# A change to a kernel

A Trainium2 kernel in raw Bass. Each change is traced through the code before it is run; then its result is given, and at the end why.

## The inputs

From the reference program:

~~~python
kernel_name = 'mk_sandwich_d1_jaxref_r4_36eee2'
~~~

The reference program's inputs, by name, type and shape:

~~~text
L0_attn_x: float32 [4, 1024, 512]
L0_attn_w_qkv: float32 [1536, 512]
L0_attn_b_qkv: float32 [1536]
L0_attn_w_out: float32 [512, 512]
L0_attn_b_out: float32 [512]
L0_ffn_gate_w: float32 [512, 1536]
L0_ffn_up_w: float32 [512, 1536]
L0_ffn_down_w: float32 [1536, 512]
L0_ffn_gate_scale: float32 [1536]
L0_ffn_up_scale: float32 [1536]
L0_ffn_down_scale: float32 [512]
~~~

## The kernel

This version passes the check below. Parts that the changes do not touch are left out, as marked.

~~~python
from contextlib import ExitStack
import numpy as np
import concourse.bass as bass
from concourse import mybir
F32 = mybir.dt.float32
F16 = mybir.dt.float16
U32 = mybir.dt.uint32
ALU = mybir.AluOpType
ACT = mybir.ActivationFunctionType
AX = mybir.AxisListType
P = 128
D = 512
KT = D // P
I = 1536
# ... lines 15 to 18 left out
TOK = 256
T = TOK // P
# ... lines 21 to 27 left out
STATE_SHIFT = 17
def sandwich(nc, x, w_qkv_t, b_qk, b_v, w_out_t, b_out, gate_w, up_w, down_w, gate_s, up_s, down_s,
# ... lines 30 to 33 left out
    x_u = x.rearrange("(n t p) d -> n p t d", t=T, p=P)
    out_u = out.rearrange("(n t p) d -> n t p d", t=T, p=P)
    with ExitStack() as ctx:
        def sb(name, shape, dt=F32):
            return ctx.enter_context(nc.sbuf_tensor(name, shape, dt))
        def sem(name):
            return ctx.enter_context(nc.semaphore(name))
        dram_qk = nc.dram_tensor("dram_qk", [units, 2, 2, KT, P, TOK], F16, kind="Internal").ap()
        dram_kd = nc.dram_tensor("dram_kd", [units, 2, KT, P, TOK], F16, kind="Internal").ap()
        dram_v = nc.dram_tensor("dram_v", [units, T, P, 2 * D], F16, kind="Internal").ap()
        w_pool = sb("w_pool", [P, KT * 3 * D])
        w_halves = w_pool[:, :].bitcast(F16).rearrange("p (s k n) -> p s k n", s=2, k=KT)
        wqkv_hi, wqkv_lo = w_halves[:, 0], w_halves[:, 1]
        h_hl = w_pool[:, 0:3072].bitcast(F16).rearrange("p (s k t) -> p s k t", s=2, k=IT)
# ... lines 48 to 50 left out
        wout_hl = sb("wout_hl", [P, 2, KT, D], F16)
        gate_q = sb("gate_q", [P, KT, I], F16)
        up_q = sb("up_q", [P, KT, I], F16)
        down_q = sb("down_q", [P, IT, D], F16)
        mask = sb("mask", [P, H, P])
# ... lines 56 to 62 stand in the diff
        gs_t = sb("gs_t", [P, IT])
        us_t = sb("us_t", [P, IT])
        small = sb("small", [P, 64])
        row_max = sb("row_max", [P, 12])
        row_sum = sb("row_sum", [P, 4])
        eps_t = sb("eps_t", [P, 2, T])
        qk_hl = sb("qk_hl", [P, 2, 2 * KT, TOK], F16)
        q32 = sb("q32", [P, 2, 2, TOK])
        kd32 = sb("kd32", [P, KT, TOK])
        kd_hl = sb("kd_hl", [P, 2, KT, TOK], F16)
        v32 = sb("v32", [P, T, D])
        vv = sb("vv", [P, T, 2 * D], F16)
        att_pool = sb("att_pool", [P, KT * 3 * D])
        f_pool = sb("f_pool", [P, 8192])
        pr_hl = att_pool[:, 4096:KT * 3 * D].bitcast(F16).rearrange("p (s h c) -> p s h c", s=2, h=H)
        w_stage = att_pool[:, :].rearrange("p (k n) -> p k n", k=KT)
        stacks = [half.bitcast(F16).rearrange("p (s h t) -> p s h t", s=2, h=H)
                  for half in (att_pool[:, 0:4096], f_pool[:, 0:4096])]
        kt_0 = sb("kt_0", [P, T, 2, D], F16)
        vva_0 = sb("vva_0", [P, T, 2 * D], F16)
        kt = [kt_0[:, :], f_pool[:, 4096:5120].bitcast(F16).rearrange("p (t s d) -> p t s d", t=T, s=2)]
        vva = [vva_0[:, :], f_pool[:, 5120:6144].bitcast(F16).rearrange("p (t c) -> p t c", t=T)]
        x1_hl = f_pool[:, 6144:8192].bitcast(F16).rearrange("p (u s k t) -> p u s k t", u=2, s=2, k=KT)
        f_stage = [f_pool[:, n * I:(n + 1) * I] for n in range(3)]
        f_magic = [f_pool[:, n * I:(n + 1) * I] for n in (3, 4)]
        qn_pool = sb("qn_pool", [P, 2 * KT * TOK])
        qn = qn_pool[:, :].bitcast(F16).rearrange("p (u s k t) -> p u s k t", u=2, s=2, k=KT)
        wout_stage = qn_pool[:, :].rearrange("p (k d) -> p k d", k=KT)
        state = sb("state", [P, KT, DH])
        state_d = sb("state_d", [P, KT, DH])
# ... lines 93 to 98 stand in the diff
        o_scale = sb("o_scale", [P, 2, 5, T])
        xr = sb("xr", [P, 3, T, D])
        y32 = sb("y32", [P, T, D])
        hl_1 = sb("hl_1", [P, T, 2, D], F16)
# ... lines 103 to 105 left out
        bank = [ctx.enter_context(nc.psum_tensor(f"bank{n}", [P, D], F32)) for n in range(6)]
        att = ctx.enter_context(nc.psum_tensor("att", [P, 2 * D], F32))
        b_gate, b_up = bank[0], bank[1]
        b_t = [bank[2][:, :], bank[3][:, :]]
        b_s = [bank[4], bank[5]]
        b_y = [att[:, 0:D], att[:, D:2 * D]]
        w_in = [sem(f"w_in{k}") for k in range(KT)]
        eye_in = sem("eye_in")
        bias_in, tab_in, scl_in, wout_in, decay_in = (
            sem("bias_in"), sem("tab_in"), sem("scl_in"), sem("wout_in"), sem("decay_in"))
        f_in = [sem(f"f_in{n}") for n in range(3)]
        chain = sem("chain")
        w_max, w_max_all = sem("w_max"), sem("w_max_all")
        w_hi_d, w_lo_d, w_scale_d = sem("w_hi_d"), sem("w_lo_d"), sem("w_scale_d")
        row_max_d, row_sum_d, row_sum_mm, root_d, norms_d = (
            sem("row_max_d"), sem("row_sum_d"), sem("row_sum_mm"), sem("root_d"), sem("norms_d"))
        f_magic_d, f_sum_d, f_q_d = sem("f_magic_d"), sem("f_sum_d"), sem("f_q_d")
        wout_max, wout_max_all, wout_scale_d = sem("wout_max"), sem("wout_max_all"), sem("wout_scale_d")
# ... lines 124 to 129 stand in the diff
        q_in = [sem("q_in0"), sem("q_in1")]
        xr_in = [sem(f"xr_in{n}") for n in range(3)]
        x_turned = [sem("x_turned0"), sem("x_turned1")]
# ... lines 133 to 136 left out
        qk_mm, v_mm, score_mm, carry_mm, state_mm, att_mm = (
            sem("qk_mm"), sem("v_mm"), sem("score_mm"), sem("carry_mm"), sem("state_mm"), sem("att_mm"))
        out_mm, gate_mm, up_mm, down_mm = sem("out_mm"), sem("gate_mm"), sem("up_mm"), sem("down_mm")
        x_hi_d, x_lo_d = sem("x_hi_d"), sem("x_lo_d")
# ... lines 141 to 153 left out
        bn_d = [sem(f"bn_d{n}") for n in range(4)]
        mv_d = [sem(f"mv_d{n}") for n in range(4)]
        ve_d = [sem(f"ve_d{n}") for n in range(4)]
# ... lines 157 to 163 stand in the diff
                engine.wait_ge(done, count)
        def piece_in(n):
            w, k = (gate_w, up_w, down_w)[n // 4], n % 4
# ... lines 167 to 169 left out
        def stage_for(n):
            return f_stage[n % 3] if n < 8 else f_stage[n % 3].rearrange("p (c n) -> p c n", n=D)
# ... lines 172 to 177 left out
        def x_src(n):
            return xr[:, n % 2]
        def x_half(n):
            if n % 2:
                return hl_1[:, :]
            return p32[:, :].rearrange("p t d -> p (t d)").bitcast(F16).rearrange("p (t s d) -> p t s d", t=T, s=2)
        x_odd = xr[:, 2].rearrange("p t d -> p (t d)").bitcast(F16).rearrange("p (s k t) -> p s k t", s=2, k=KT)
# ... lines 185 to 188 left out
        def qk_bank(n, i):
            if n < LEAD:
                return (b_t + b_y)[i]
            return (b_gate, b_up)[i % 2][:, :]
# ... lines 193 to 198 left out
        def by_head(half):
            return half.rearrange("p (h c) -> p h c", h=HG)
# ... lines 201 to 204 left out
        def third(w, part, half):
            return w[:, 2 * half:2 * half + 2, part * D:(part + 1) * D]
        def strip(j):
            return slice(DH * j, DH * (j + 1))
# ... lines 209 to 217 left out
            return n - n // chunks
        block = ctx.enter_context(nc.Block())
        @block.sync
# ... lines 221 to 226 stand in the diff
            def turn_x(n):
                for t in range(T):
                    sp.wait_ge(x_lo_d, 2 * n + t + 1)
                    if t == 0:
                        at_least(sp, v_mm, 2 * (n - 1))
                    sp.dma_start_transpose(turned(x_mov(n).rearrange("p s k t -> p (s k) t"), t),
                                           x_half(n)[:, t].rearrange("p s d -> p (s d)")
# ... lines 234 to 241 left out
            def turn_x1(u):
                for t in range(T):
                    sp.wait_ge(x1_lo_d, 2 * u + t + 1)
                    if t == 0:
                        at_least(sp, up_mm, 6 * (u - 1))
# ... lines 247 to 267 left out
            def may_load(s):
# ... lines 269 to 273 left out
                else:
                    sp.wait_ge(wout_lo_d, 1)
                    sp.wait_ge(*((f_q_d, 12) if s else (w_lo_d, 6)))
# ... lines 277 to 305 left out
            def load_xr(s):
# ... lines 307 to 312 left out
                sp.dma_start(xr[:, s % 3], x_u[s]).then_inc(xr_in[s % 3], 16)
# ... lines 314 to 316 left out
            def load_piece(n):
                at_least(sp, f_q_d, n - 2)
                sp.dma_start(stage_for(n), piece_in(n)).then_inc(f_in[n % 3], 16)
            def ahead(k):
                if k + 3 < units:
                    load_x(k + 3)
# ... lines 323 to 330 left out
                spill_kd(k)
                if k == 0:
# ... lines 333 to 339 stand in the diff
            turn_x(0)
            sp.dma_start(decay_k[:, :], decay_k_c).then_inc(decay_in, 16)
            for n in range(3):
                load_piece(n)
            load_x(2)
# ... lines 345 to 351 left out
            for s in range(units + 2):
                n, u, v = s + LEAD, s - 1, s - 2
                attends = s < units
# ... lines 355 to 364 left out
                if attends:
# ... lines 366 to 372 left out
                if attends:
# ... lines 374 to 379 left out
        def _(act):
            def w_hi(dst, src):
                nc.scalar.activation(dst, src, ACT.Copy, scale=small[:, 11:12]).then_inc(w_hi_d, 1)
# ... lines 383 to 405 stand in the diff
                nc.scalar.copy(qk_hl[:, 0, 2 * i:2 * i + 2].rearrange("p k t -> p (k t)"),
                               q32[:, i].rearrange("p k t -> p (k t)")).then_inc(q_hi_d, 1)
            def k_hi(n, i):
                act.wait_ge(qk_mm, 4 * n + i + 1)
                at_least(act, k_spilled, 32 * n)
                for j in range(2):
                    o = 2 * i + j
                    ins = nc.scalar.activation(qk_hl[:, 0, o], qk_bank(n, i)[:, j * TOK:(j + 1) * TOK],
                                               ACT.Identity, bias=bqk[:, o:o + 1])
                ins.then_inc(k_hi_d, 1)
            def kd_hi(n):
                at_least(act, kd_spilled, 32 * n)
                for i in range(2):
                    act.wait_ge(kd_d, 2 * n + i + 1)
                    nc.scalar.copy(kd_hl[:, 0, 2 * i:2 * i + 2].rearrange("p k t -> p (k t)"),
                                   kd32[:, 2 * i:2 * i + 2].rearrange("p k t -> p (k t)")).then_inc(kd_hi_d, 1)
            def v_hi(n):
                for t in range(T):
                    act.wait_ge(v_d, 2 * n + t + 1)
                    at_least(act, v_spilled[t], 16 * n)
                    nc.scalar.copy(vv[:, t].rearrange("p (h s d) -> p h s d", h=H, s=2)[:, :, 0],
                                   v32[:, t].rearrange("p (h d) -> p h d", h=H)).then_inc(v_hi_d, 1)
            def probs_hi(s, c, half):
                if c and half == 0:
                    act.wait_ge(att_mm, 2 * s + 1)
                for g in range(2 * half, 2 * half + 2):
                    act.wait_ge(p_d, 8 * s + 4 * c + g + 1)
                    nc.scalar.copy(pr_hl[:, 0, heads(g)], by_head(p32[:, g % 2])).then_inc(p_hi_d, 1)
            def state_hi(s, c):
# ... lines 435 to 442 left out
                for j in range(HG):
                    ins = nc.scalar.activation(state_hl[strip(j), 0, :, strip(j)], state[strip(j)], ACT.Copy,
                                               scale=2.0 ** -STATE_SHIFT)
# ... lines 446 to 455 left out
            def y_normalise(u, t):
                act.wait_ge(rs_d[LN_Y], 2 * u + t + 1)
                normalised(LN_Y, y32[:, t], y32[:, t], t).then_inc(nrm_d[LN_Y], 1)
            def x1_hi(u, t):
                act.wait_ge(rs_d[LN_X1], 2 * u + t + 1)
                if t == 0:
                    act.wait_ge(o_turned, 32 * (u + 1))
                normalised(LN_X1, y32[:, t], xr[:, u % 3, t], t).then_inc(nrm_d[LN_X1], 1)
                normalised(LN_X1, hl_1[:, t, 0], xr[:, u % 3, t], t).then_inc(x1_hi_d, 1)
            def y2_normalise(v, t):
                act.wait_ge(rs_d[LN_Y2], 2 * v + t + 1)
                normalised(LN_Y2, y2[:, t], y2[:, t], t).then_inc(nrm_d[LN_Y2], 1)
            def silu(v, i):
                act.wait_ge(gate_mm, 6 * v + i + 1)
                if i:
                    act.wait_ge(h_d, 6 * v + i)
                for j in range(2):
                    ins = nc.scalar.activation(sil[:, j], b_gate[:, j * TOK:(j + 1) * TOK], ACT.Silu,
                                               scale=gs_t[:, 2 * i + j:2 * i + j + 1])
                ins.then_inc(silu_d, 1)
            def h_hi(v, i):
                act.wait_ge(h_d, 6 * v + i + 1)
                nc.scalar.copy(h_hl[:, 0, 2 * i:2 * i + 2].rearrange("p k t -> p (k t)"),
# ... lines 479 to 498 stand in the diff
                q_hi(k, 0)
                q_hi(k, 1)
                k_hi(k, 2)
                if k + 2 < units:
                    x_normalise(k + 2)
                k_hi(k, 3)
                if k + 2 < units:
                    x_hi(k + 2)
                kd_hi(k)
                if k == 4:
                    act.wait_ge(wout_scale_d, 1)
                    nc.scalar.activation(wout_hl[:, 0], wout_stage, ACT.Copy, scale=small[:, 18:19]
# ... lines 511 to 513 left out
            def early(s):
# ... lines 515 to 517 left out
                probs_hi(s, 0, 0)
                state_hi(s, 0)
                q_hi(n, 0)
                probs_hi(s, 0, 1)
# ... lines 522 to 527 left out
                probs_hi(s, 1, 0)
# ... lines 529 to 532 left out
                probs_hi(s, 1, 1)
# ... lines 534 to 537 left out
            def slot(s):
                n, u, v = s + LEAD, s - 1, s - 2
                attends, projects = s < units, u < units
                if attends:
                    probs_hi(s, 0, 0)
# ... lines 543 to 554 stand in the diff
                silu(v, 2)
                if projects:
                    y_normalise(u, 1)
                h_hi(v, 2)
                silu(v, 3)
                if attends:
                    probs_hi(s, 1, 0)
                if projects:
                    x1_hi(u, 0)
                h_hi(v, 3)
                if attends:
                    probs_hi(s, 1, 1)
                silu(v, 4)
                if projects:
                    x1_hi(u, 1)
                h_hi(v, 4)
                silu(v, 5)
                if attends:
                    state_hi(s, 1)
                h_hi(v, 5)
                if attends:
# ... lines 576 to 584 left out
        def _(pe):
            def sum_rows():
                pe.wait_ge(eps_d, 3)
                pe.wait_ge(row_sum_d, 1)
                nc.tensor.matmul(b_gate[:, 0:4], ones, row_sum[:, :], start=True, stop=True).then_inc(row_sum_mm, 1)
# ... lines 590 to 596 stand in the diff
                pe.wait_ge(wout_max, 1)
# ... lines 598 to 606 stand in the diff
                    pe.wait_ge(q_d, 2 * n + i - 1)
                elif n == LEAD:
                    pe.wait_ge(norms_d, 2)
                    pe.wait_ge(wout_scale_d, 1)
                else:
                    pe.wait_ge(v_d, 2 * (n - 1) + i + 1)
# ... lines 613 to 620 stand in the diff
                                                   x_mov(n)[:, b, k], start=(k == 0 and q == 0),
                                                   stop=(k == KT - 1 and q == 2))
# ... lines 623 to 629 stand in the diff
                    pe.wait_ge(k_lo_d, 2 * n + t + 1)
                for k in range(KT):
                    for q, (a, b) in enumerate(((0, 0), (0, 1), (1, 0))):
                        ins = nc.tensor.matmul(v_bank(n, t), x_mov(n)[:, b, k, t * P:(t + 1) * P],
                                               (wqkv_hi, wqkv_lo)[a][:, k, 2 * D:3 * D],
                                               start=(k == 0 and q == 0), stop=(k == KT - 1 and q == 2))
                ins.then_inc(v_mm, 1)
            def scores(s, c, half):
                if c == 0 and half == 0:
# ... lines 639 to 641 left out
                for g in range(2 * half, 2 * half + 2):
                    at_least(pe, p_d, 8 * s + 4 * c + g - 1)
                    for j in range(HG):
                        ins = nc.tensor.matmul(b_s[g % 2][:, j * P:(j + 1) * P],
# ... lines 646 to 700 left out
            def gate_up(v, i):
# ... lines 702 to 709 left out
                for w, b, done in ((gate_q, b_gate, gate_mm), (up_q, b_up, up_mm)):
# ... lines 711 to 715 left out
                    for j in range(2):
                        o = 2 * i + j
                        for k in range(KT):
                            for part in range(2):
                                ins = nc.tensor.matmul(b[:, j * TOK:(j + 1) * TOK], w[:, k, o * P:(o + 1) * P],
                                                       x1_hl[:, v % 2, part, k], start=(k == 0 and part == 0),
                                                       stop=(k == KT - 1 and part == 1))
                    ins.then_inc(done, 1)
            def down(v, t, first, last):
                for k in range(first, last):
# ... lines 726 to 735 left out
                    for part in range(2):
                        ins = nc.tensor.matmul((b_gate, b_up)[t][:, :], h_hl[:, part, k, t * P:(t + 1) * P],
                                               down_q[:, k], start=(k == 0 and part == 0),
                                               stop=(k == IT - 1 and part == 1))
# ... lines 740 to 749 stand in the diff
                    sum_rows()
                project_v(k, 0)
                project_v(k, 1)
            def early(s):
# ... lines 754 to 756 left out
                project_qk(n, 0)
                scores(s, 0, 1)
                project_qk(n, 1)
# ... lines 760 to 762 left out
                project_qk(n, 2)
                attend(s, 0)
                scores(s, 1, 0)
                project_qk(n, 3)
# ... lines 767 to 771 left out
            def slot(s):
                u, v = s - 1, s - 2
                attends, projects = s < units, u < units
# ... lines 775 to 785 left out
                if attends:
# ... lines 787 to 789 left out
                if attends:
                    scores(s, 1, 1)
                gate_up(v, 4)
                if attends:
                    carry_and_state(s, 1)
                gate_up(v, 5)
                if attends:
# ... lines 797 to 799 left out
                        for t in range(T):
                            down(v, t, first, last)
# ... lines 802 to 808 stand in the diff
                if s < 2:
                    early(s)
# ... lines 811 to 813 left out
        def _(pool):
            def inverse_std(ln, val, cols):
                nc.gpsimd.tensor_tensor(rstd[:, ln, 2, cols], mv[:, ln, cols, 1], eps_t[:, 0, cols],
                                        ALU.add).then_inc(ve_d[ln], 1)
                pool.wait_ge(ve_d[ln], val)
                nc.gpsimd.tensor_tensor(rstd[:, ln, 0, cols], rstd[:, ln, 2, cols], eps_t[:, 1, cols],
                                        ALU.pow).then_inc(pow_d[ln], 1)
                pool.wait_ge(pow_d[ln], val)
                for t in range(T)[cols]:
                    ins = nc.gpsimd.tensor_scalar(rstd[:, ln, 1, t:t + 1], mv[:, ln, t, 0:1], -1.0,
                                                  rstd[:, ln, 0, t:t + 1], ALU.mult, ALU.mult)
                ins.then_inc(rs_d[ln], 1)
# ... lines 826 to 832 stand in the diff
                inverse_std(ln, 2 * u + t + 1, slice(t, t + 1))
            def x_lo(n):
                for t in range(T):
                    pool.wait_ge(x_hi_d, 2 * n + t + 1)
                    nc.gpsimd.tensor_tensor(x_half(n)[:, t, 1], x_src(n)[:, t], x_half(n)[:, t, 0], ALU.subtract
# ... lines 838 to 866 left out
            def probs_lo(s, c, half):
                for g in range(2 * half, 2 * half + 2):
                    pool.wait_ge(p_hi_d, 8 * s + 4 * c + g + 1)
                    nc.gpsimd.tensor_tensor(pr_hl[:, 1, heads(g)], by_head(p32[:, g % 2]),
                                            pr_hl[:, 0, heads(g)], ALU.subtract).then_inc(p_lo_d, 1)
            def residual(u, t):
                pool.wait_ge(nrm_d[LN_Y], 2 * u + t + 1)
# ... lines 874 to 878 left out
            def h_lo(v, i):
                pool.wait_ge(h_hi_d, 6 * v + i + 1)
                nc.gpsimd.tensor_tensor(h_hl[:, 1, 2 * i:2 * i + 2].rearrange("p k t -> p (k t)"), h32[:, i % 2],
                                        h_hl[:, 0, 2 * i:2 * i + 2].rearrange("p k t -> p (k t)"),
                                        ALU.subtract).then_inc(h_lo_d, 1)
            def final(v, t):
                pool.wait_ge(nrm_d[LN_Y2], 2 * v + t + 1)
                nc.gpsimd.tensor_tensor(y2[:, t], xr[:, v % 3, t], y2[:, t], ALU.add).then_inc(fin_d, 1)
            nc.gpsimd.memset(eps_t[:, 0, :], EPS).then_inc(eps_d, 1)
            nc.gpsimd.memset(eps_t[:, 1, :], -0.5).then_inc(eps_d, 1)
# ... lines 889 to 895 stand in the diff
            def ahead(k):
                if k + 2 < units:
                    inverse_std_x(k + 2)
# ... lines 899 to 905 left out
                if k == 12:
                    pool.wait_ge(norms_d, 2)
                    nc.gpsimd.tensor_tensor(small[:, 51:52], small[:, 50:51], eps_t[:, 1, 0:1], ALU.pow
# ... lines 909 to 911 left out
            pool.wait_ge(tab_in, 16 * N_TAB)
            pool.wait_ge(row_sum_mm, 1)
            def early(s):
# ... lines 915 to 929 left out
                probs_lo(s, 1, 0)
# ... lines 931 to 935 left out
                probs_lo(s, 1, 1)
                kd_lo(n)
                v_lo(n)
            def slot(s):
                n, u, v = s + LEAD, s - 1, s - 2
                attends, projects = s < units, u < units
                if attends:
# ... lines 943 to 955 stand in the diff
                    inverse_std_of(LN_Y, u, 1)
                    residual(u, 0)
                    residual(u, 1)
                h_lo(v, 2)
                if projects:
                    inverse_std_of(LN_X1, u, 0)
                if attends:
                    state_decay(s, 1)
                    probs_lo(s, 1, 0)
# ... lines 965 to 967 left out
                h_lo(v, 3)
                if attends:
                    probs_lo(s, 1, 1)
                if projects:
                    x1_lo(u, 1)
                h_lo(v, 4)
                h_lo(v, 5)
# ... lines 975 to 984 left out
        def _(dve):
            links = [0]
            def link(ins):
                links[0] += 1
                ins.then_inc(chain, 1)
                dve.wait_ge(chain, links[0])
            def col(a, n=1):
                return small[:, a:a + n]
            def power_of_two(dst, src, low, high):
# ... lines 994 to 1010 stand in the diff
                link(nc.vector.tensor_reduce(col(6), b_gate[:, 0:P], AX.X, ALU.max))
                power_of_two(col(9), col(6), 2.0 ** -30, 2.0 ** 35)
# ... lines 1013 to 1024 stand in the diff
            def w_lo(n, lo, hi, src):
                dve.wait_ge(w_hi_d, n + 1)
                nc.vector.scalar_tensor_tensor(out=lo, in0=src, scalar=col(11), in1=hi, op0=ALU.mult,
                                               op1=ALU.subtract).then_inc(w_lo_d, 1)
# ... lines 1029 to 1034 stand in the diff
                nc.vector.tensor_scalar(buf, buf, E4M3_TINY, E4M3_MAGIC, ALU.max, ALU.mult).then_inc(f_magic_d, 1)
            def rounded_sum(n):
                dve.wait_ge(f_magic_d, n + 1)
                nc.vector.tensor_tensor(f_stage[n % 3], f_stage[n % 3], f_magic[n % 2], ALU.add).then_inc(f_sum_d, 1)
            def rounded(n):
                dve.wait_ge(f_sum_d, n + 1)
                nc.vector.tensor_tensor(piece_out(n), f_stage[n % 3], f_magic[n % 2], ALU.subtract
                                        ).then_inc(f_q_d, 1)
            def limits():
                dve.wait_ge(wout_in, 32)
                dve.wait_ge(scl_in, 16 * N_SCL)
                nc.vector.tensor_reduce(col(21), gs_t[:, :], AX.X, ALU.max, apply_absolute_value=True)
                nc.vector.tensor_reduce(col(22), us_t[:, :], AX.X, ALU.max, apply_absolute_value=True)
                nc.vector.tensor_reduce(col(20), wout_stage.rearrange("p k n -> p (k n)"), AX.X, ALU.max,
                                        apply_absolute_value=True).then_inc(wout_max, 1)
            def scale_wout():
                dve.wait_ge(wout_max_all, 1)
                link(nc.vector.tensor_reduce(col(36, 3), b_up[:, 0:3 * P].rearrange("p (n q) -> p n q", n=3), AX.X,
                                             ALU.max))
                power_of_two(col(16), col(36), 2.0 ** -60, 2.0 ** 100)
                link(nc.vector.tensor_scalar(col(17), col(16), 2.0 ** -13, None, ALU.mult))
# ... lines 1056 to 1063 left out
            def row_limit(n):
                dve.wait_ge(f_q_d, n + 1)
                ins = nc.vector.tensor_reduce(row_max[:, n:n + 1], piece_out(n), AX.X, ALU.max,
                                              apply_absolute_value=True)
                ins.then_inc(row_max_d, 1)
            def row_sums():
# ... lines 1070 to 1073 left out
                link(nc.vector.tensor_reduce(row_sum[:, 0:2], row_max[:, 0:8].rearrange("p (w k) -> p w k", w=2), AX.X,
                                             ALU.add))
                nc.vector.tensor_scalar(row_sum[:, 2:4], row_sum[:, 0:2], 0.0, col(25), ALU.mult, ALU.add
                                        ).then_inc(row_sum_d, 1)
            def norms():
                dve.wait_ge(row_sum_mm, 1)
                nc.vector.tensor_scalar(col(26, 4), b_gate[:, 0:4], 1.0, None, ALU.mult).then_inc(norms_d, 1)
                dve.wait_ge(norms_d, 1)
                link(nc.vector.tensor_scalar(col(24), col(26), 2.0 ** -60, None, ALU.add))
                nc.vector.tensor_scalar(col(50), col(27), 2.0 ** -60, col(24), ALU.add, ALU.mult).then_inc(norms_d, 1)
            def scale_h():
                dve.wait_ge(root_d, 1)
                link(nc.vector.reciprocal(col(52), col(51)))
                link(nc.vector.tensor_tensor(col(53), col(37), col(38), ALU.mult))
                link(nc.vector.scalar_tensor_tensor(out=col(54), in0=col(52), scalar=float(D), in1=col(53),
                                                    op0=ALU.mult, op1=ALU.mult))
                power_of_two(col(55), col(54), 2.0 ** -60, 2.0 ** 100)
                link(nc.vector.tensor_scalar(col(56), col(55), 2.0 ** -14, None, ALU.mult))
                link(nc.vector.reciprocal(col(57), col(56)))
                nc.vector.tensor_scalar(us_t[:, :], us_t[:, :], col(57), None, ALU.mult)
                link(nc.vector.tensor_scalar(ds_t[:, :], ds_t[:, :], col(56), col(28), ALU.mult, ALU.add))
# ... lines 1095 to 1101 stand in the diff
                for t in range(T):
                    moments(LN_X, 2 * n + t + 1, x_src(n)[:, t], t)
            def k_lo(n, i):
                dve.wait_ge(k_hi_d, 2 * n + i - 1)
                at_least(dve, kd_lo_d, 2 * (n - 1) + i - 1)
# ... lines 1107 to 1110 left out
                for j in range(2):
                    o = 2 * i + j
                    half = qk_bank(n, i)[:, j * TOK:(j + 1) * TOK]
                    ins = nc.vector.scalar_tensor_tensor(
                        out=kd32[:, o - KT].rearrange("p (t c) -> p t c", t=T),
                        in0=half.rearrange("p (t c) -> p t c", t=T), scalar=bqk[:, o:o + 1],
                        in1=decay_k[:, o - KT].unsqueeze(1).to_broadcast([P, T, P]), op0=ALU.add, op1=ALU.mult)
                ins.then_inc(kd_d, 1)
                for j in range(2):
                    o = 2 * i + j
                    ins = nc.vector.scalar_tensor_tensor(out=qk_hl[:, 1, o], in0=qk_bank(n, i)[:, j * TOK:(j + 1) * TOK],
                                                         scalar=bqk[:, o:o + 1], in1=qk_hl[:, 0, o],
                                                         op0=ALU.add, op1=ALU.subtract)
                ins.then_inc(k_lo_d, 1)
            def v_sum(n, t):
                dve.wait_ge(v_mm, 2 * n + t + 1)
                at_least(dve, v_lo_d, 2 * (n - 1) + t + 1)
                nc.vector.tensor_tensor(v32[:, t], v_bank(n, t), bv[:, :], ALU.add).then_inc(v_d, 1)
            def masked(s, c, half):
                for g in range(2 * half, 2 * half + 2):
                    dve.wait_ge(score_mm, 8 * s + 4 * c + g + 1)
                    at_least(dve, p_lo_d, 8 * s + 4 * c + g - 1)
                    nc.vector.tensor_tensor(by_head(p32[:, g % 2]), by_head(b_s[g % 2][:, :]),
                                            mask[:, heads(g)], ALU.mult).then_inc(p_d, 1)
            def o_heads(c):
                return o32[:, c].rearrange("p (h d) -> p h d", d=DH)
            def carry_and_state(s, c):
                if has_carry(s, c):
                    dve.wait_ge(carry_mm, carries(s, c) + 1)
                    at_least(dve, o_lo_d, 2 * s)
                    nc.vector.tensor_tensor(o_heads(c), b_t[0].rearrange("p (h d) -> p h d", d=DH),
                                            over_d(decay_q[:, :]), ALU.mult).then_inc(carry_d, 1)
                if has_state(s, c):
# ... lines 1144 to 1147 left out
                    for j in range(HG):
                        r = strip(j)
                        ins = nc.vector.tensor_tensor(
# ... lines 1151 to 1153 left out
            def state_lo(s, c):
# ... lines 1155 to 1157 left out
                for j in range(HG):
                    r = strip(j)
                    ins = nc.vector.scalar_tensor_tensor(out=state_hl[r, 1, :, r], in0=state[r],
# ... lines 1161 to 1163 left out
            def out_sum(s, c):
                n = 2 * s + c + 1
                dve.wait_ge(att_mm, n)
                if has_carry(s, c):
                    dve.wait_ge(carry_d, carries(s, c) + 1)
                    ins = nc.vector.tensor_tensor(o_heads(c), att_out(0), o_heads(c), ALU.add)
# ... lines 1170 to 1175 left out
            def o_max(s, c):
                dve.wait_ge(o_d, 2 * s + c + 1)
                nc.vector.tensor_reduce(o_scale[:, s % 2, 0, c:c + 1], o32[:, c], AX.X, ALU.max,
                                        apply_absolute_value=True).then_inc(o_max_d, 1)
# ... lines 1180 to 1190 left out
            def o_lo(s):
                for c in range(T):
                    dve.wait_ge(o_hi_d, 2 * s + c + 1)
                    nc.vector.scalar_tensor_tensor(out=hl_1[:, c, 1], in0=o32[:, c],
                                                   scalar=o_scale[:, s % 2, 3, c:c + 1], in1=hl_1[:, c, 0],
                                                   op0=ALU.mult, op1=ALU.subtract).then_inc(o_lo_d, 1)
            def y_moments(u, t):
                dve.wait_ge(out_mm, 2 * u + t + 1)
                at_least(dve, x1_lo_d, 2 * (u - 1) + t + 1)
                nc.vector.scalar_tensor_tensor(out=y32[:, t], in0=b_y[t], scalar=o_scale[:, u % 2, 4, t:t + 1],
                                               in1=bo[:, :], op0=ALU.mult, op1=ALU.add).then_inc(y_d, 1)
                dve.wait_ge(y_d, 2 * u + t + 1)
                moments(LN_Y, 2 * u + t + 1, y32[:, t], t)
            def x1_moments(u, t):
                dve.wait_ge(x1_d, 2 * u + t + 1)
                moments(LN_X1, 2 * u + t + 1, xr[:, u % 3, t], t)
            def product(v, i):
# ... lines 1208 to 1211 left out
                for j in range(2):
                    ins = nc.vector.scalar_tensor_tensor(out=h32[:, i % 2, j * TOK:(j + 1) * TOK],
                                                         in0=b_up[:, j * TOK:(j + 1) * TOK],
                                                         scalar=us_t[:, 2 * i + j:2 * i + j + 1], in1=sil[:, j],
                                                         op0=ALU.mult, op1=ALU.mult)
                ins.then_inc(h_d, 1)
            def y2_scale(v, t):
                dve.wait_ge(down_mm, 2 * v + t + 1)
                at_least(dve, stored[t], 16 * v)
                nc.vector.tensor_tensor(y2[:, t], (b_gate, b_up)[t][:, :], ds_t[:, :], ALU.mult
                                        ).then_inc(y2_d, 1)
# ... lines 1223 to 1229 stand in the diff
                    moments_x(k + 2)
                if k < 12:
                    magic(k)
# ... lines 1233 to 1254 left out
            dve.wait_ge(tab_in, 16 * N_TAB)
# ... lines 1256 to 1285 left out
            def slot(s):
                u, v = s - 1, s - 2
                attends, projects = s < units, u < units
# ... lines 1289 to 1334 left out
def constants():
# ... lines 1336 to 1344 left out
    return {
# ... lines 1346 to 1349 left out
        "eye_c": np.eye(P),
    }
def kernel(L0_attn_x, L0_attn_w_qkv, L0_attn_b_qkv, L0_attn_w_out, L0_attn_b_out, L0_ffn_gate_w, L0_ffn_up_w,
# ... lines 1353 to 1357 left out
    def columns(a):
        return a.reshape(-1, P).T
    x = np.asarray(L0_attn_x)
    b_qkv = np.asarray(L0_attn_b_qkv)
# ... lines 1362 to 1368 stand in the diff
        "gate_w": np.asarray(L0_ffn_gate_w),
        "up_w": np.asarray(L0_ffn_up_w),
        "down_w": np.asarray(L0_ffn_down_w),
        "gate_s": columns(np.asarray(L0_ffn_gate_scale)),
        "up_s": columns(np.asarray(L0_ffn_up_scale)),
# ... lines 1374 to 1382 left out
    args["out"] = nc.dram_tensor("out_x", (x.shape[0] * x.shape[1], D), F32, kind="ExternalOutput").ap()
# ... lines 1384 to 1386 left out
~~~

## The check

Each version is built for the chip and then run in the instruction-level simulator with its race detector on. The run must end, and the outputs must be finite and agree with the reference within bounds. A version can fail by a data race, a semaphore race, a deadlock, NaN or inf, wrong values, a read of memory that it has not written, or a refusal by the build. The simulator fills memory that was never written with NaN and refuses most reads of bytes that still belong to an earlier tile.

## Change 1, to the kernel above

~~~diff
--- before.py
+++ after.py
@@ -56,7 +56,7 @@
         decay_q = sb("decay_q", [P, H])
         decay_k = sb("decay_k", [P, KT, P])
         lam = sb("lam", [P, KT])
-        bqk = sb("bqk", [P, 2 * KT])
+        bqk = sb("bqk", [P, 3 * KT])
         bv = sb("bv", [P, D])
         bo = sb("bo", [P, D])
         ds_t = sb("ds_t", [P, D])
@@ -93,6 +93,8 @@
         state_hl = sb("state_hl", [P, 2, KT, P], F16)
         eye = state[:, :, :].rearrange("p k d -> p (k d)")
         ones = state_d[:, :, :].rearrange("p k d -> p (k d)")
+        warm = ones.bitcast(F16)
+        x_first = f_magic[0][:, 0:KT * TOK].rearrange("p (k t) -> p k t", k=KT)
         p32 = sb("p32", [P, 2, D])
         o32 = sb("o32", [P, T, D])
         o_t = sb("o_t", [P, 2, KT, TOK], F16)
@@ -124,6 +126,7 @@
         wout_hi_d, wout_lo_d = sem("wout_hi_d"), sem("wout_lo_d")
         eps_d = sem("eps_d")
         x_in = [sem("x_in0"), sem("x_in1")]
+        x_first_in, x_first_mm, x_first_d, bv_in = sem("x_first_in"), sem("x_first_mm"), sem("x_first_d"), sem("bv_in")
         stack_in = [sem("stack_in0"), sem("stack_in1")]
         kt_in = [sem("kt_in0"), sem("kt_in1")]
         v_in = [sem("v_in0"), sem("v_in1")]
@@ -157,7 +160,7 @@
         pow_d = [sem(f"pow_d{n}") for n in range(4)]
         rs_d = [sem(f"rs_d{n}") for n in range(4)]
         nrm_d = [sem(f"nrm_d{n}") for n in range(4)]
-        N_BIAS, N_TAB, N_SCL = 2, 3, 3
+        N_TAB, N_SCL = 3, 3
         LN_X, LN_Y, LN_X1, LN_Y2 = range(4)
         def at_least(engine, done, count):
             if count > 0:
@@ -221,6 +224,8 @@
         def _(sp):
             def load_x(n):
                 at_least(sp, x_lo_d, 2 * (n - 1))
+                if n == 2:
+                    sp.wait_ge(x_first_mm, 2)
                 sp.dma_start(x_src(n), x_u[n]).then_inc(x_in[n % 2], 16)
             def turned(half, t):
                 return half[:, :, t * P:(t + 1) * P]
@@ -333,7 +338,8 @@
                     sp.dma_start(bo[:, :], b_out).then_inc(wout_in, 16)
                     for dst, src in ((mask[:, :, :], mask_c), (decay_q[:, :], decay_q_c), (lam[:, :], lam_c)):
                         sp.dma_start(dst, src).then_inc(tab_in, 16)
-            load_x(0)
+            for t, landed in enumerate((x_first_in, x_in[0])):
+                sp.dma_start(x_src(0)[:, t], x_u[0, :, t]).then_inc(landed, 16)
             for k in range(KT):
                 sp.dma_start(w_stage[:, k], w_qkv_t[k * P:(k + 1) * P, :]).then_inc(w_in[k], 16)
             load_x(1)
@@ -383,23 +389,32 @@
             def normalised(ln, dst, src, t):
                 return nc.scalar.activation(dst, src, ACT.Identity, scale=rstd[:, ln, 0, t:t + 1],
                                             bias=rstd[:, ln, 1, t:t + 1])
+            def x_normalise_tile(n, t):
+                act.wait_ge(rs_d[LN_X], n + 2 if n else t + 1)
+                normalised(LN_X, x_src(n)[:, t], x_src(n)[:, t], t).then_inc(nrm_d[LN_X], 1)
             def x_normalise(n):
-                act.wait_ge(rs_d[LN_X], n + 1)
                 for t in range(T):
-                    normalised(LN_X, x_src(n)[:, t], x_src(n)[:, t], t).then_inc(nrm_d[LN_X], 1)
+                    x_normalise_tile(n, t)
+            def x_hi_tile(n, t):
+                act.wait_ge(nrm_d[LN_X], 2 * n + t + 1)
+                nc.scalar.copy(x_half(n)[:, t, 0], x_src(n)[:, t]).then_inc(x_hi_d, 1)
+            def x_first_tile(t):
+                act.wait_ge(x_first_mm, t + 1)
+                nc.scalar.copy(x_first[:, :, t * P:(t + 1) * P],
+                               b_s[t].rearrange("p (k c) -> p k c", k=KT)).then_inc(x_first_d, 1)
             def x_hi(n):
                 if n >= 2:
                     act.wait_ge(*x_landed(n - 2))
                 for t in range(T):
-                    act.wait_ge(nrm_d[LN_X], 2 * n + t + 1)
-                    nc.scalar.copy(x_half(n)[:, t, 0], x_src(n)[:, t]).then_inc(x_hi_d, 1)
+                    x_hi_tile(n, t)
             def q_hi(n, i):
                 act.wait_ge(qk_mm, 4 * n + i + 1)
                 at_least(act, q_lo_d, 2 * (n - 1) + i + 1)
                 for j in range(2):
                     o = 2 * i + j
                     ins = nc.scalar.activation(q32[:, i, j], qk_bank(n, i)[:, j * TOK:(j + 1) * TOK],
-                                               ACT.Identity, bias=bqk[:, o:o + 1])
+                                               ACT.Identity, bias=bqk[:, o:o + 1],
+                                               scale=1.0 if n else small[:, 11:12])
                 ins.then_inc(q_d, 1)
                 at_least(act, q_spilled, 32 * n)
                 act.wait_ge(q_d, 2 * n + i + 1)
@@ -479,20 +494,25 @@
                                h32[:, i % 2]).then_inc(h_hi_d, 1)
             act.dma_start(eye, eye_c).then_inc(eye_in, 16)
             act.dma_start(bqk[:, :], b_qk).then_inc(bias_in, 16)
-            act.dma_start(bv[:, :], b_v).then_inc(bias_in, 16)
+            act.wait_ge(eps_d, 3)
+            nc.scalar.activation(small[:, 63:64], eps_t[:, 0, 0:1], ACT.Silu)
+            x_normalise_tile(0, 0)
+            x_hi_tile(0, 0)
+            x_normalise_tile(0, 1)
+            x_first_tile(0)
+            x_hi_tile(0, 1)
+            x_first_tile(1)
+            act.dma_start(bv[:, :], b_v).then_inc(bv_in, 16)
             act.dma_start(gs_t[:, :], gate_s).then_inc(scl_in, 16)
             act.dma_start(us_t[:, :], up_s).then_inc(scl_in, 16)
             act.dma_start(ds_t[:, :], down_s).then_inc(scl_in, 16)
-            act.wait_ge(eps_d, 3)
-            nc.scalar.activation(small[:, 63:64], eps_t[:, 0, 0:1], ACT.Silu)
-            x_normalise(0)
-            x_hi(0)
             act.wait_ge(w_scale_d, 1)
-            for part in range(3):
+            for part in (1, 2, 0):
                 for half in range(2):
                     w_hi(third(wqkv_hi, part, half), third(w_stage, part, half))
-            x_normalise(1)
-            x_hi(1)
+                if part == 1:
+                    x_normalise(1)
+                    x_hi(1)
             def ahead(k):
                 if k:
                     v_hi(k - 1)
@@ -543,12 +563,12 @@
                 silu(v, 0)
                 if attends:
                     state_hi(s, 0)
+                h_hi(v, 0)
+                if attends:
+                    probs_hi(s, 0, 1)
+                silu(v, 1)
                 if v >= 1:
                     y2_normalise(v - 1, 1)
-                h_hi(v, 0)
-                if attends:
-                    probs_hi(s, 0, 1)
-                silu(v, 1)
                 h_hi(v, 1)
                 if projects:
                     y_normalise(u, 0)
@@ -590,7 +610,6 @@
             def spread(out, col):
                 return nc.tensor.matmul(out, small[:, col:col + 1].to_broadcast([P, P]), eye, start=True, stop=True)
             def spread_w_max():
-                pe.wait_ge(eye_in, 16)
                 pe.wait_ge(w_max, 1)
                 spread(b_gate[:, 0:P], 5).then_inc(w_max_all, 1)
             def spread_wout_max():
@@ -598,9 +617,26 @@
                 for n in range(3):
                     ins = spread(b_up[:, n * P:(n + 1) * P], 20 + n)
                 ins.then_inc(wout_max_all, 1)
+            def constant_products(count):
+                for n in range(count):
+                    nc.tensor.matmul(b_up[:, 0:2 * P], warm[:, 0:P], warm, start=True, stop=True)
+            def turn_first(t):
+                pe.wait_ge(nrm_d[LN_X], t + 1)
+                for k in range(KT):
+                    ins = nc.tensor.transpose(b_s[t][:, k * P:(k + 1) * P], x_src(0)[:, t, k * P:(k + 1) * P], eye)
+                ins.then_inc(x_first_mm, 1)
+            def project_first(o):
+                for k in range(KT):
+                    ins = nc.tensor.matmul(qk_bank(0, o // 2)[:, o % 2 * TOK:(o % 2 + 1) * TOK],
+                                           w_stage[:, k, o * P:(o + 1) * P], x_first[:, k], start=(k == 0),
+                                           stop=(k == KT - 1))
+                if o % 2:
+                    ins.then_inc(qk_mm, 1)
             def project_qk(n, i):
-                if i == 0:
+                if i == 0 or n == 0 and i == 2:
                     pe.wait_ge(*x_landed(n))
+                if n == 1 and i == 0:
+                    pe.wait_ge(w_lo_d, 6)
                 if n < LEAD:
                     at_least(pe, q_d if i < 2 else k_lo_d, 2 * (n - 1) + i % 2 + 1)
                 elif i >= 2:
@@ -613,8 +649,8 @@
                 for j in range(2):
                     o = 2 * i + j
                     for k in range(KT):
-                        if n == 0 and j == 0 and (i == 0 and k % 2 == 0 or i == 2 and k == 0):
-                            pe.wait_ge(w_lo_d, i + k // 2 + 1 if i == 0 else 4)
+                        if n == 0 and i == 2 and j == 0 and k % 2 == 0:
+                            pe.wait_ge(w_lo_d, k // 2 + 1)
                         for q, (a, b) in enumerate(((0, 0), (0, 1), (1, 0))):
                             ins = nc.tensor.matmul(qk_bank(n, i)[:, j * TOK:(j + 1) * TOK],
                                                    (wqkv_hi, wqkv_lo)[a][:, k, o * P:(o + 1) * P],
@@ -623,7 +659,7 @@
                 ins.then_inc(qk_mm, 1)
             def project_v(n, t):
                 if n == 0:
-                    pe.wait_ge(w_lo_d, 6)
+                    pe.wait_ge(w_lo_d, 4)
                 if n < LEAD:
                     at_least(pe, v_d, 2 * (n - 1) + t + 1)
                 else:
@@ -740,10 +776,11 @@
                 if last == IT:
                     ins.then_inc(down_mm, 1)
             def ahead(k):
-                if k == 2:
+                if k == 3:
                     spread_wout_max()
-                project_qk(k, 0)
-                project_qk(k, 1)
+                if k:
+                    project_qk(k, 0)
+                    project_qk(k, 1)
                 project_qk(k, 2)
                 project_qk(k, 3)
                 if k == 12:
@@ -802,7 +839,21 @@
                 else:
                     for t in range(T):
                         down(v, t, 0, IT)
+            pe.wait_ge(eps_d, 3)
+            constant_products(40)
+            pe.wait_ge(eye_in, 16)
+            turn_first(0)
+            constant_products(6)
+            turn_first(1)
+            constant_products(12)
+            pe.wait_ge(x_first_d, 2)
+            for k in range(KT):
+                pe.wait_ge(w_in[k], 16)
+            project_first(0)
             spread_w_max()
+            project_first(1)
+            project_first(2)
+            project_first(3)
             for k in range(LEAD):
                 ahead(k)
             for s in range(units + 2):
@@ -826,7 +877,10 @@
             def inverse_std_x(n):
                 pool.wait_ge(mv_d[LN_X], 2 * n + 2)
                 at_least(pool, nrm_d[LN_X], 2 * n)
-                inverse_std(LN_X, n + 1, slice(0, T))
+                inverse_std(LN_X, n + 2, slice(0, T))
+            def inverse_std_first(t):
+                pool.wait_ge(mv_d[LN_X], t + 1)
+                inverse_std(LN_X, t + 1, slice(t, t + 1))
             def inverse_std_of(ln, u, t):
                 pool.wait_ge(mv_d[ln], 2 * u + t + 1)
                 at_least(pool, x1_hi_d if ln == LN_X1 else nrm_d[ln], 2 * (u - 1) + t + 1)
@@ -889,7 +943,8 @@
             nc.gpsimd.memset(ones, 1.0).then_inc(eps_d, 1)
             nc.gpsimd.memset(state_hl[:, :], 0.0).then_inc(state_0, 1)
             pool.wait_ge(eps_d, 3)
-            inverse_std_x(0)
+            for t in range(T):
+                inverse_std_first(t)
             x_lo(0)
             inverse_std_x(1)
             x_lo(1)
@@ -943,13 +998,13 @@
                     state_decay(s, 0)
                 if attends:
                     probs_lo(s, 0, 0)
+                h_lo(v, 0)
                 if v >= 1:
                     inverse_std_of(LN_Y2, v - 1, 1)
-                h_lo(v, 0)
+                if attends:
+                    probs_lo(s, 0, 1)
                 if v >= 1:
                     final(v - 1, 1)
-                if attends:
-                    probs_lo(s, 0, 1)
                 h_lo(v, 1)
                 if projects:
                     inverse_std_of(LN_Y, u, 0)
@@ -994,17 +1049,14 @@
                 link(nc.vector.tensor_scalar(dst.bitcast(U32), src.bitcast(U32), EXPONENT, None, ALU.bitwise_and))
                 link(nc.vector.tensor_scalar(dst, dst, low, high, ALU.max, ALU.min))
             def prepare_qkv():
+                dve.wait_ge(bias_in, 16)
+                link(nc.vector.tensor_reduce(col(7), bqk[:, :], AX.X, ALU.max, apply_absolute_value=True))
+                nc.vector.tensor_scalar(col(4), col(7), 1.0 / 256.0, None, ALU.mult)
                 for k in range(KT):
                     dve.wait_ge(w_in[k], 16)
                     ins = nc.vector.tensor_reduce(col(k), w_stage[:, k], AX.X, ALU.max, apply_absolute_value=True)
                     if k == KT - 1:
                         link(ins)
-                    if k == 1:
-                        dve.wait_ge(bias_in, 16 * N_BIAS)
-                        nc.vector.tensor_reduce(col(7), bqk[:, :], AX.X, ALU.max, apply_absolute_value=True)
-                        link(nc.vector.tensor_reduce(col(8), bv[:, :], AX.X, ALU.max, apply_absolute_value=True))
-                        link(nc.vector.tensor_tensor(col(7), col(7), col(8), ALU.max))
-                        nc.vector.tensor_scalar(col(4), col(7), 1.0 / 256.0, None, ALU.mult)
                 nc.vector.tensor_reduce(col(5), col(0, 5), AX.X, ALU.max).then_inc(w_max, 1)
                 moments_x(1)
                 dve.wait_ge(w_max_all, 1)
@@ -1013,12 +1065,13 @@
                 link(nc.vector.tensor_scalar(col(10), col(9), 2.0 ** -5, None, ALU.mult))
                 nc.vector.reciprocal(col(11), col(10)).then_inc(w_scale_d, 1)
                 dve.wait_ge(w_scale_d, 1)
-                nc.vector.tensor_scalar(bqk[:, :], bqk[:, :], col(11), None, ALU.mult)
+                link(nc.vector.tensor_scalar(bqk[:, :], bqk[:, :], col(11), None, ALU.mult))
+                for n, part in enumerate((1, 2, 0)):
+                    for half in range(2):
+                        w_lo(2 * n + half, third(wqkv_lo, part, half), third(wqkv_hi, part, half),
+                             third(w_stage, part, half))
+                dve.wait_ge(bv_in, 16)
                 link(nc.vector.tensor_scalar(bv[:, :], bv[:, :], col(11), None, ALU.mult))
-                for part in range(3):
-                    for half in range(2):
-                        w_lo(2 * part + half, third(wqkv_lo, part, half), third(wqkv_hi, part, half),
-                             third(w_stage, part, half))
                 link(nc.vector.tensor_tensor(col(12), col(10), col(10), ALU.mult))
                 link(nc.vector.scalar_tensor_tensor(out=col(13), in0=col(12), scalar=2.0 ** P_SHIFT, in1=col(10),
                                                     op0=ALU.mult, op1=ALU.mult))
@@ -1029,6 +1082,8 @@
             def magic(n):
                 dve.wait_ge(f_in[n % 3], 16 * (n // 3 + 1))
                 at_least(dve, f_q_d, n - 1)
+                if n == 0:
+                    dve.wait_ge(qk_mm, 2)
                 buf = f_magic[n % 2]
                 link(nc.vector.tensor_scalar(buf.bitcast(U32), f_stage[n % 3].bitcast(U32), EXPONENT, None,
                                              ALU.bitwise_and))
@@ -1095,7 +1150,10 @@
             def moments(ln, val, src, t):
                 nc.vector.bn_stats(stats[:, ln, t], src).then_inc(bn_d[ln], 1)
                 dve.wait_ge(bn_d[ln], val)
-                at_least(dve, rs_d[ln], (val - 1) // 2 if ln == LN_X else val - T)
+                if ln == LN_X:
+                    at_least(dve, rs_d[ln], (val - 1) // 2 + 1 if val > T else 0)
+                else:
+                    at_least(dve, rs_d[ln], val - T)
                 nc.vector.bn_aggr(mv[:, ln, t], stats[:, ln, t]).then_inc(mv_d[ln], 1)
             def moments_x(n):
                 dve.wait_ge(x_in[n % 2], 16 * (n // 2 + 1))
@@ -1223,7 +1281,9 @@
             def y2_moments(v, t):
                 dve.wait_ge(y2_d, 2 * v + t + 1)
                 moments(LN_Y2, 2 * v + t + 1, y2[:, t], t)
-            moments_x(0)
+            for t, landed in enumerate((x_first_in, x_in[0])):
+                dve.wait_ge(landed, 16)
+                moments(LN_X, t + 1, x_src(0)[:, t], t)
             prepare_qkv()
             def ahead(k):
                 if k + 2 < units:
@@ -1362,7 +1422,7 @@
     laid = {
         "x": x.reshape(-1, D),
         "w_qkv_t": np.asarray(L0_attn_w_qkv).T,
-        "b_qk": columns(b_qkv[:2 * D]),
+        "b_qk": columns(b_qkv),
         "b_v": rows(b_qkv[2 * D:]),
         "w_out_t": np.asarray(L0_attn_w_out).T,
         "b_out": rows(np.asarray(L0_attn_b_out)),
~~~

### Trace

1. Hunks in order.
- `bqk` grows to 12 columns.
- `warm` and `x_first` become views of `ones` and `f_magic[0]`.
- New semaphores are `x_first_in`, `x_first_mm`, `x_first_d` and `bv_in`; `N_BIAS` goes.
- `load_x(2)` gains a wait, and x(0) arrives as two DMAs.
- ACT: per-tile normalise/hi, `x_first_tile`, and a scale in `q_hi`; the prologue is reordered and w_hi runs as parts 1, 2, 0. The y2 normalise moves in the slot.
- PE: `constant_products` (b_up), `turn_first` (b_s), and `project_first` (qk_bank(0, 0..1)). `project_qk` and `project_v` waits change, and `spread_wout_max` moves to k == 3.
- Pool: `inverse_std_first`, rs_d counts n + 2, slot order.
- DVE: `prepare_qkv` reordered, `magic(0)` waits qk_mm 2, `moments` thresholds change, x(0) moments run per tile.
- Host: `columns(b_qkv)`.

2. Bias shape: 1536 / 128 = 12 columns and `3 * KT` = 12, so the DMA sizes agree. Columns 8 to 11 hold the v bias, so `col(7)` still covers it. q and k read columns 0 to 7 as before.

3. Does `warm` read written, finite bytes? `ones` is 128 fp32, so 256 fp16. The Pool memset is the third eps_d increment, and PE has `pe.wait_ge(eps_d, 3)`. The halves of 1.0 are 0x0000 and 0x3F80, both finite. The output b_up[:, 0:256] lies in bank 1, is started fresh each time, and is not read before later start=True writes. This is harmless.

4. x(0) arrival. Tile 0 increments x_first_in to 16 and tile 1 takes x_in[0] to 16. Then load_x(2) takes x_in[0] to 32, and `moments_x(2)` waits 16 * 2 = 32. The counts hold.

5. LN_X counts. Pool raises rs_d to 1, 2 for n = 0, then 3 for n = 1 and 4 for n = 2. ACT waits t + 1 for n = 0, else n + 2. For n = 1, DVE has val 3 and 4: `(val - 1) // 2 + 1` = 2 and 2, so both old mv columns were consumed. For n = 2, val 5 and 6 give 3 and 3. Pool overwrites rstd for n = 1 only after nrm_d 2. All agree.

6. The fp32 transposes. `turn_first(t)` waits nrm_d t + 1 and eye_in, and reads xr[:, 0]; four 128-column pieces fill bank 4 or 5. ACT waits x_first_mm t + 1 and copies into x_first, which is f_pool 4608 to 5632. PE waits x_first_d 2 before the products. While ACT reads bank 4, PE writes bank 5 or bank 1, so there is no bank conflict. load_x(2) overwrites xr[:, 0] only after x_first_mm 2 and x_lo_d 2. f_stage ends at 4608, so the piece loads do not touch x_first.

7. Does `magic(0)` overwrite x_first under the products? `project_first(1)` and `(3)` raise qk_mm to 1 and 2, and DVE has `dve.wait_ge(qk_mm, 2)` when n == 0. PE completes its matmuls in order, so all reads are over. Its only extra need is w_max, which DVE raises earlier, so there is no cycle.

8. Weight halves: the w_lo_d order is now k (1, 2), v (3, 4), q (5, 6). `project_qk(0, 2)` waits `k // 2 + 1`, `project_v` waits 4, and `project_qk(1, 0)` waits 6. Each w_lo waits w_hi_d n + 1 with the same part order on ACT. This is correct.

9. Value scale of the first q: the PSUM now holds unscaled products, and `q_hi(0, i)` applies `small[:, 11:12]`. Bias must be `bqk` times the same factor. ACT passed `act.wait_ge(w_scale_d, 1)`, which covers col(11). But what covers bqk? DVE writes it after that increment: `dve.wait_ge(w_scale_d, 1)` and then `link(nc.vector.tensor_scalar(bqk[:, :], bqk[:, :], col(11), ...))`. `link` raises `chain`, on which only DVE is seen to wait.

10. The ACT waits up to its first read of bqk are followed by hand. After w_scale_d: two w_hi for part 1, then `x_normalise(1)` with rs_d >= 3, then x_hi(1) with nrm_d 3 and 4 (ACT's own), then four w_hi. `ahead(0)` skips v_hi and calls `q_hi(0, 0)`: wait qk_mm >= 1, and q_lo_d is guarded out by -1.
- rs_d 3 comes from Pool after mv_d 4, which DVE raises in `moments_x(1)`, ahead of `dve.wait_ge(w_max_all, 1)` and so ahead of the scaling.
- qk_mm 1 comes from `project_first(1)`. PE has waited eps_d, eye_in, nrm_d, x_first_d, w_in and w_max, all raised before the scaling. Nothing there waits for w_lo_d, w_scale_d or chain.
So no path leads from the DVE write of bqk[:, 0:12] to the ACT read of `bqk[:, o:o + 1]`, o = 0.

11. Could the old path still hold? Previously qk_mm 1 followed w_lo_d 1, which DVE raises after the scaling. `project_qk(0, 0)` and its w_lo_d wait are gone (`if k:`), and the replacement carries none. The overview page of the Trainium skill says engines run in parallel and only semaphores order them. ACT has six large w_hi copies first, so values would likely be right in time, yet that is timing and not an order. `q_hi(0, 1)` waits qk_mm 2, which has the same gap. `k_hi(0, 2)` waits qk_mm 3, which follows w_lo_d 1 and 2, so that one is ordered.

12. bv: DVE waits bv_in 16 before scaling, and v_sum reads on the same engine after the link. This closes.

13. Moving `spread_wout_max` to k == 3: PE reaches it after ahead(2), which needs DVE results of step 1. The place of `scale_wout` on DVE is left out. ACT needs wout_scale_d only at k == 4, so no cycle shows.

14. Slot swaps: ACT runs h_hi(0), probs_hi(0, 1), silu(1), y2_normalise; Pool runs h_lo(0), inverse LN_Y2, probs_lo(0, 1), final. Pool's final still follows ACT's normalise by nrm_d, and masked g = 3 needs p_lo_d of g = 1 only. The DVE and PE slot lines are left out; no printed cycle appears.

15. Weighing: the counts, banks and new views hold. The bqk write on DVE against the bqk read in `q_hi(0, 0)` and `q_hi(0, 1)` on ACT has no semaphore between them on any schedule, and it comes early. The forecast is that the race detector reports a data race on bqk; otherwise the values would probably come out right.

Verdict before the run: it fails with a data race (chance of passing: 14 in 100).

### Result

The version failed with a data race.

~~~text
RaceCondition: Single-core race (core 0)
READ(bqk) without proper synchronization with prior op WRITE(bqk) which is DVE instruction #21, but this READ is only synchronized with DVE instructions through #20.
Prior Instruction I-14042 : DVE TensorScalarPtr wait:S[w_scale_d]>=1 out=[dt.float32@bqk_set:[[12, 128], [1, 12]]] in=[dt.float32@bqk_set:[[12, 128], [1, 12]], dt.float32@small_set+11:[[64, 128], [1, 1]]] op0=AluOpType.mult reverse0=False op1=AluOpType.bypass reverse1=False apply_transpose=False is_tensor_scalar_addr=False is_scalar_tensor_tensor=False is_tensor_tensor_scan=False negate_second_output=False  update:S[chain]++1
Current Instruction I-1027 : ACT Activation wait:S[qk_mm]>=1 out=[dt.float32@q32_set:[[1024, 128], [1, 256]]] in=[dt.float32@bank2_set:[[512, 128], [1, 256]], dt.float32@bqk_set:[[12, 128], [1, 1]], dt.float32@small_set+11:[[64, 128], [1, 1]], 0] func=ActivationFunctionType.Identity 
~~~

## Trying a fix

Steps 9 to 11 found this fault: DVE instruction #21 is the `bqk` scaling, which raises `chain`. The ACT read in `q_hi(0, 0)`, behind `qk_mm` 1, is ordered only through DVE #20. ACT needs a wait on `w_lo_d` 1, raised after that link.

~~~diff
--- before.py
+++ after.py
@@ -409,4 +409,6 @@
                     x_hi_tile(n, t)
             def q_hi(n, i):
+                if n == 0:
+                    act.wait_ge(w_lo_d, 1)
                 act.wait_ge(qk_mm, 4 * n + i + 1)
                 at_least(act, q_lo_d, 2 * (n - 1) + i + 1)
~~~

The first `w_lo` follows DVE's `chain` wait for the scaled `bqk`, so `w_lo_d` 1 orders both `q_hi(0, 0)` and `q_hi(0, 1)`. It needs only `w_hi_d` 1, and ACT issues all six `w_hi` before `ahead(0)`, so no cycle arises. The later `w_lo_d` increments come from DVE in order. The main risk is a second fault in left-out lines, such as another bias or bank wait, which this early race hid. Chance of passing: 84 in 100.

The patched version passed the check.

The run confirms that the added wait removes the reported race and that no second fault shows in the simulator; the patched version was not run on a chip. The patch cures the fault and keeps the whole change. It gives up any overlap of the first `q_hi` with the first `w_lo`. Raising `w_scale_d` from the scaling of `bqk` would also order the read, but would hold back every `w_hi` until that scaling is done. It would also need a `link` on the reciprocal in place of DVE's own `dve.wait_ge(w_scale_d, 1)`, which stands ahead of the scaling and would otherwise never pass.

## Why change 1 failed

The rule is from the skill's overview: only semaphores order engines, and unsynchronised access to the same memory is a real hazard. Before the change, `project_qk(0, 0)` waited for `w_lo_d` 1 ahead of its product, so its completion also covered the scaled bias. A chip could add an unscaled bias to q, though six `w_hi` copies make that unlikely in time (not run).

The trace in hindsight. The forecast before the first run was right. Steps 9 to 11 decided it, and they hold. Recounting the other numbers (rs_d 1 to 4, `(val - 1) // 2 + 1` = 2, 2, 3, 3, x_first at 4608 to 5632, the -1 guard) gives the same values. Steps 13 and 14 rested partly on left-out lines, the place of the wout scaling and the DVE and PE slots. The patched version keeps those moves and the new views and passes, which settles them in the simulator only. The gap of `q_hi(0, 1)` in step 11 is closed by the same wait, since ACT passes it before either call reads the bias.

To carry over. When a matmul is moved ahead of the weight preparation it used to wait for, list what its completion semaphore proved to the consumers besides the product. Here it also covered a bias scaled in place on another engine.
